# A change to a kernel

A Trainium2 kernel in raw Bass. Each change is traced through the code before it is run; then its result is given, and at the end why.

## The inputs

The reference program's inputs, by name, type and shape:

~~~text
x: float32 [8, 256, 256]
ctx_1024: float32 [8, 256, 256]
L0_xattn_Wq: float32 [256, 256]
L0_xattn_bq: float32 [256]
L0_xattn_Wk: float32 [256, 256]
L0_xattn_bk: float32 [256]
L0_xattn_Wv: float32 [256, 256]
L0_xattn_bv: float32 [256]
L0_xattn_Wo: float32 [256, 256]
L0_xattn_bo: float32 [256]
L0_ffn_router_w1: float32 [256, 128]
L0_ffn_router_w2: float32 [128, 16]
L0_ffn_w1: float32 [16, 256, 512]
L0_ffn_w2: float32 [16, 256, 512]
L0_ffn_w3: float32 [16, 512, 256]
L1_xattn_Wq: float32 [1024, 256]
L1_xattn_bq: float32 [1024]
L1_xattn_Wk: float32 [1024, 256]
L1_xattn_bk: float32 [1024]
L1_xattn_Wv: float32 [1024, 256]
L1_xattn_bv: float32 [1024]
L1_xattn_Wo: float32 [256, 1024]
L1_ffn_router_w: float32 [8, 256]
L1_ffn_w1: float32 [256, 3072]
L1_ffn_w2: float32 [3072, 256]
L2_ffn_ln_gamma: float32 [256]
L2_ffn_ln_beta: float32 [256]
L2_ffn_fc1_q: int32 [256, 1024]
L2_ffn_fc1_scales: float32 [2, 1024]
L2_ffn_fc1_bias: float32 [1024]
L2_ffn_fc2_q: int32 [1024, 256]
L2_ffn_fc2_scales: float32 [8, 256]
L2_ffn_fc2_bias: float32 [256]
L3_xattn_in_proj_weight: float32 [768, 256]
L3_xattn_in_proj_bias: float32 [768]
L3_xattn_out_proj_weight: float32 [256, 256]
L3_xattn_out_proj_bias: float32 [256]
L3_ffn_weight: float32 [256, 256]
L3_ffn_bias: float32 [256]
~~~

## The kernel

This version passes the check below. Parts that the changes do not touch are left out, as marked.

~~~python
from contextlib import ExitStack
import concourse.bass as bass
from concourse import mybir
P = 128
F32 = mybir.dt.float32
F32R = mybir.dt.float32r
I32 = mybir.dt.int32
U32 = mybir.dt.uint32
ALU = mybir.AluOpType
ACT = mybir.ActivationFunctionType
AX = mybir.AxisListType
B, S, D = 8, 256, 256
TILES = B * S // P
KC = D // P
TB = S // P
EPS = 1e-5
BANK = 512
def first(n):
    return isinstance(n, int) and n == 0
def after(engine, sem, n):
    if not (isinstance(n, int) and n <= 0):
        engine.wait_ge(sem, n)
class Chip:
    pass
def norm_stats(nc, dve, src, sem, buf, tile0, n, count, at=0):
    for j in range(n):
        last = nc.vector.bn_stats(buf.stats[:, at + j, :], src[:, tile0 + j, :])
    last.then_inc(sem["stats"], 1)
    dve.wait_ge(sem["stats"], count + 1)
# ... lines 30 to 32 left out
    last.then_inc(sem["aggr"], 1)
    dve.wait_ge(sem["aggr"], count + 1)
    nc.vector.tensor_tensor(buf.veps[:, at:at + n], buf.veps[:, at:at + n], buf.mv[:, at:at + n, 1], ALU.add).then_inc(sem["veps"], 1)
def norm_rstd(nc, pool, chip, sem, buf, n, count, at=0):
    pool.wait_ge(sem["veps"], count + 1)
    nc.gpsimd.tensor_tensor(buf.rstd[:, at:at + n], buf.veps[:, at:at + n], chip.minus_half[:, 0:n], ALU.pow).then_inc(sem["rstd"], 1)
def norm_apply(nc, dve, src, sem, buf, tile0, n, count, out, sem_out, at=0):
    dve.wait_ge(sem["rstd"], count + 1)
# ... lines 41 to 70 left out
    norm_apply(nc, dve, chip.x, sem, chip.early, g * GT, GT, g, chip.early.hn[:, g * GT:(g + 1) * GT, :], sem["hn"], g * GT)
def stage_semaphores(nc, chip, stage, names):
    sems = {name: nc.alloc_semaphore(name=f"{stage}_{name}") for name in names.split()}
    chip.sems.this_stage += sems.values()
    return sems
class SemaphoreReuse:
    def __init__(self):
        self.last_stage, self.this_stage = [], []
    def next_stage(self):
        self.last_stage, self.this_stage = self.this_stage, []
# ... lines 81 to 83 left out
class Bufs:
    pass
def norm_buffers(nc, ctx, stage, n):
    buf = Bufs()
    buf.stats = ctx.enter_context(nc.sbuf_tensor(f"{stage}_stats", [P, n, 6], F32))
    buf.mv = ctx.enter_context(nc.sbuf_tensor(f"{stage}_mv", [P, n, 2], F32))
    buf.veps = ctx.enter_context(nc.sbuf_tensor(f"{stage}_veps", [P, n], F32))
    buf.rstd = ctx.enter_context(nc.sbuf_tensor(f"{stage}_rstd", [P, n], F32))
    return buf
def wide_front(nc, chip, ctx, stage):
    p = Bufs()
    p.at = (nc.sbuf_usable_end - 3 * 4 * KC * S) // 32 * 32
    p.ctxT, p.ctx_hi, p.ctx_lo = (nc.alloc_sbuf_tensor_at(f"{stage}_{name}", [P, KC, S], dt, offset=p.at + 4 * KC * S * i)
                                  for i, (name, dt) in enumerate((("ctxT", F32), ("ctx_hi", F32R), ("ctx_lo", F32R))))
    p.sem = {name: nc.alloc_semaphore(name=f"{stage}_{name}") for name in "ctx ctx_hi ctx_lo ahead".split()}
# ... lines 99 to 105 stand in the diff
    NCH = E // P
    HPC = P // HD
    NU = NCH * TB
    NB = 2
# ... lines 110 to 112 left out
    CPR = BANK // S
    NKQ = NCH // CPR
    NV = TB * E // BANK
# ... lines 116 to 129 left out
    def rows(h):
# ... lines 131 to 138 left out
    with ExitStack() as ctx:
        def sb(name, shape, dt=F32):
            return ctx.enter_context(nc.sbuf_tensor(f"{stage}_{name}", shape, dt))
        def pb(name, shape):
            return ctx.enter_context(nc.psum_tensor(f"{stage}_{name}", shape, F32))
        nb = norm_buffers(nc, ctx, stage, TB)
        hn = sb("hn", [P, TB, D])
        hT_hi, hT_lo = sb("hT_hi", [P, KC, S], F32R), sb("hT_lo", [P, KC, S], F32R)
        ctxT, ctx_hi, ctx_lo = p.ctxT, p.ctx_hi, p.ctx_lo
        fresh = {what: [sb(f"{what}_fresh_{n}", [P, CPR, S], F32R) for n in ("hi", "lo")] for what in "kq"}
# ... lines 149 to 160 left out
        ps_T = [p.banks[2 + i][:, :].rearrange("p (k i s) -> p k i s", k=KC, i=2) for i in range(2)]
# ... lines 162 to 166 left out
        sem = stage_semaphores(nc, chip, stage,
                   "stats aggr veps rstd hn zeros proj0 proj1 out hT_hi hT_lo k_hi k_lo "
                   "q_hi q_lo vb score nmax prob rinv probn T probT pv oT oT_lo Wo_hi Wo_lo xadd wload x x_rest "
                   "k_placed0 k_placed1 k_placed2 k_placed3 q_placed0 q_placed1 q_placed2 q_placed3 e_stats e_aggr e_veps e_rstd e_hn")
        chip.sems.this_stage += p.sem.values()
        sem.update(p.sem)
        e_sem = {name: sem["e_" + name] for name in "stats aggr veps rstd hn".split()}
# ... lines 174 to 199 left out
        def _(sp):
# ... lines 201 to 205 left out
            for s in range(chip.x_early, GROUPS):
# ... lines 207 to 209 left out
            def place(f, what, i, parts=("hi", "lo")):
                sp.wait_ge(sem[what + "_lo"], f * NCH + (i + 1) * CPR)
                hi, lo = fresh[what]
                for half in range(2):
                    own, other = rows(half)
                    heads = slice(2 * CPR * i + half, 2 * CPR * (i + 1), 2)
                    copies = [(k_hi, own, hi), (k_hi, other, hi), (k_lo, own, lo)] if what == "k" else [(q2, own, hi), (q2, other, lo)]
                    for to, at, part in copies if len(parts) == 2 else copies[1:]:
                        sp.dma_start(to[at, heads, :].bitcast(F32), part[own, :, :].bitcast(F32)).then_inc(placed(f, what, i)[0], 16)
            def places(b, more, part=None):
                for s in range(NU):
# ... lines 221 to 223 left out
                    if s == LAG + 2 and part is not None:
                        prefetch.part(sp, sem["wload"], part)
# ... lines 226 to 228 left out
            place(0, "q", 0, parts=("lo",))
            place(0, "k", 1)
            places(0, True)
            n = prefetch.beside(sp, sem["wload"])
            for b in range(1, B - 1):
                places(b, True, b - 1 if b - 1 < prefetch.early_parts else None)
# ... lines 235 to 241 stand in the diff
            def claim(f, name):
                r = order(f).index(name)
                if r >= NPB:
# ... lines 245 to 251 left out
            def front(f, name):
                if name == "hT":
                    pe.wait_ge(sem["hn"], f + 1)
                else:
# ... lines 256 to 259 left out
                    W, W_hi, W_lo = weights[name[0]]
# ... lines 261 to 266 left out
                elif name[0] == "v":
                    half, j = divmod(name[1], TB)
                    passes = [(c, wt, kc) for c, wt in ((ctx_hi, W_hi), (ctx_hi, W_lo), (ctx_lo, W_hi)) for kc in range(KC)]
                    for n, (c, wt, kc) in enumerate(passes):
                        last = nc.tensor.matmul(ps[:, :], c[:, kc, j * P:(j + 1) * P], wt[:, kc, half * BANK:(half + 1) * BANK],
                                                start=(n == 0), stop=(n == len(passes) - 1))
                else:
                    hi, lo = (ctx_hi, ctx_lo) if name[0] == "k" else (hT_hi, hT_lo)
# ... lines 275 to 281 left out
            def scores(b, u):
# ... lines 283 to 291 left out
                last.then_inc(sem["score"], 1)
# ... lines 293 to 363 left out
                nc.vector.tensor_tensor(hT_lo[:, :, :], bank(f, "hT")[:, :].rearrange("p (k s) -> p k s", k=KC), hT_hi[:, :, :].bitcast(F32),
                                        ALU.subtract).then_inc(sem["hT_lo"], 1)
# ... lines 366 to 386 left out
                dve.wait_ge(sem["score"], b * NU + u + 1)
# ... lines 388 to 422 left out
                        norm_apply(nc, dve, chip.x, sem, nb, (b + 1) * TB, TB, b + 1, hn, sem["hn"])
# ... lines 424 to 436 left out
            norm_apply(nc, dve, chip.x, sem, nb, 0, TB, 0, hn, sem["hn"])
# ... lines 438 to 455 left out
        def _(act):
            def context_high(f):
# ... lines 458 to 460 left out
                nc.scalar.copy(ctx_hi[:, :, :], ctxT[:, :, :]).then_inc(sem["ctx_hi"], 1)
            def hT_high(f):
                act.wait_ge(*projected(f, "hT"))
                nc.scalar.copy(hT_hi[:, :, :], bank(f, "hT")[:, :].rearrange("p (k s) -> p k s", k=KC)).then_inc(sem["hT_hi"], 1)
# ... lines 465 to 486 left out
            def keep_probT(b, u):
# ... lines 488 to 491 left out
                nc.scalar.copy(probT[:, c % 2, :, :, qt * P:(qt + 1) * P], ps_T[u % 2][:, :, :, :]).then_inc(sem["probT"], 1)
# ... lines 493 to 516 left out
            def place_first_queries():
                act.wait_ge(sem["q_hi"], CPR)
                for half in range(2):
                    own, other = rows(half)
                    act.dma_start(q2[own, slice(half, 2 * CPR, 2), :].bitcast(F32),
                                  fresh["q"][0][own, :, :].bitcast(F32)).then_inc(placed(0, "q", 0)[0], 16)
            def keep_first_v(i):
                act.wait_ge(*projected(0, ("v", i)))
                half, j = divmod(i, TB)
                nc.scalar.copy(vb[:, j, half * BANK:(half + 1) * BANK], bank(0, ("v", i))[:, :]).then_inc(sem["vb"], 1)
# ... lines 527 to 538 left out
                batch(b, True)
            batch(B - 1, False)
            for u in range(NU - LAG, NU + 1):
                if u < NU:
# ... lines 543 to 548 stand in the diff
            norm_rstd(nc, pool, chip, sem, nb, TB, 0)
            norm_rstd(nc, pool, chip, sem, nb, TB, 1)
            nc.gpsimd.tensor_copy(w.Wo_hi, w.WoT).then_inc(sem["Wo_hi"], 1)
            pool.wait_ge(sem["Wo_hi"], 1)
# ... lines 553 to 557 left out
def narrow_head_attention(nc, chip, stage, w, prefetch, late=(), x_rest=(), linear=None, out=None, start=(), ready=None):
# ... lines 559 to 563 left out
    NT = B * NPAIR
# ... lines 565 to 576 left out
    HALF = 64
# ... lines 578 to 630 left out
    with ExitStack() as ctx:
        def sb(name, shape, dt=F32):
            return ctx.enter_context(nc.sbuf_tensor(f"{stage}_{name}", shape, dt))
        def pb(name, shape):
            return ctx.enter_context(nc.psum_tensor(f"{stage}_{name}", shape, F32))
# ... lines 636 to 641 left out
            hn = sb("hn", [P, TB, D])
# ... lines 643 to 673 left out
        sem = {**stage_semaphores(nc, chip, stage, " ".join(name for name in names.split() if name not in made)), **made}
# ... lines 675 to 687 left out
        def _(sp):
# ... lines 689 to 692 left out
            def place(kind, u, parts=(0, 1, 2)):
                f, c = divmod(u, UPB)
                hi, lo, to = (q_hi, q_lo, qa) if kind == "q" else (k_hi, k_lo, ka)
# ... lines 696 to 731 left out
        def _(pe):
            def project(kind, n):
# ... lines 734 to 740 left out
                    pe.wait_ge(sem["hn"], n + 1)
# ... lines 742 to 745 left out
                elif kind in "qkv":
                    if n == 0:
                        pe.wait_ge(sem["W_lo"], "kqv".index(kind) + 1)
                    _, hi, lo = weights[kind]
# ... lines 750 to 787 left out
                        pe.wait_ge(sem["late"], 16 * len(late))
# ... lines 789 to 793 left out
            def scores_and_shifted(T, t, i):
                o = 1 - i
                now, behind = 0 <= T < NT, 0 <= t < NT
# ... lines 797 to 811 left out
                for half in range(2):
                    if now:
                        rows = slice(i * HALF, i * HALF + K1)
                        last_s = nc.tensor.matmul(ps_s[i][:, half, :], qa[rows, u % RING, j, half * P:(half + 1) * P], ka[rows, u % RING, j, :],
                                                  start=True, stop=True)
                    if behind:
                        rows = slice(o * HALF, o * HALF + K2)
# ... lines 819 to 821 left out
                    last_s.then_inc(sem["score"], 1)
# ... lines 823 to 844 left out
        def _(dve):
            def weights_low(kind):
                W, hi, lo = weights[kind]
                dve.wait_ge(sem["W_hi"], "kqv".index(kind) + 1)
                if kind == "q":
                    nc.vector.tensor_scalar(w.bq, w.bq, SCALE, None, ALU.mult).then_inc(sem["bq"], 1)
                    nc.vector.scalar_tensor_tensor(lo, W, SCALE, hi[:, :, :].bitcast(F32), ALU.mult, ALU.subtract).then_inc(sem["W_lo"], 1)
                else:
                    nc.vector.tensor_tensor(lo, W, hi[:, :, :].bitcast(F32), ALU.subtract).then_inc(sem["W_lo"], 1)
            def hT_low(f):
                dve.wait_ge(sem["hT_hi"], f + 1)
                nc.vector.tensor_tensor(hT_lo[:, :, :], bank("hT", f)[:, :].rearrange("p (k s) -> p k s", k=KC),
                                        hT_hi[:, :, :].bitcast(F32), ALU.subtract).then_inc(sem["hT_lo"], 1)
            def low_part(kind, f):
                lo, hi, bias = (k_lo, k_hi, w.bk) if kind == "k" else (q_lo, q_hi, w.bq)
# ... lines 860 to 884 left out
                dve.wait_ge(sem["score"], 2 * t + i + 1)
# ... lines 886 to 936 left out
                        dve.wait_ge(sem["wload"], 32)
# ... lines 938 to 993 left out
                        after(dve, sem["hTp"], f)
                        norm_apply(nc, dve, chip.x, sem, nb, f * TB, TB, f, hn, sem["hn"])
# ... lines 996 to 1010 left out
        def _(act):
            def weights_high(kind):
                W, hi, lo = weights[kind]
# ... lines 1014 to 1016 left out
                    nc.scalar.activation(hi[:, :, :], W, ACT.Copy, scale=SCALE).then_inc(sem["W_hi"], 1)
                else:
                    nc.scalar.copy(hi[:, :, :], W).then_inc(sem["W_hi"], 1)
# ... lines 1020 to 1024 left out
                act.wait_ge(sem["hTp"], f + 1)
                after(act, sem["qp"], f)
                nc.scalar.copy(hT_hi[:, :, :], bank("hT", f)[:, :].rearrange("p (k s) -> p k s", k=KC)).then_inc(sem["hT_hi"], 1)
# ... lines 1028 to 1061 left out
                    act.wait_ge(sem["late"], 16 * len(late))
# ... lines 1063 to 1109 left out
                        act.dma_start(dst, src).then_inc(sem["late"], 16)
# ... lines 1111 to 1132 left out
                    loads = prefetch(act, sem["wload"])
            act.wait_ge(sem["wload"], 16 * loads)
# ... lines 1135 to 1140 left out
                nc.gpsimd.memset(chip.minus_half[:, :], -0.5).then_inc(sem["consts"], 1)
                nc.gpsimd.memset(vb[:, :, :, :, :], 1.0).then_inc(sem["ones"], 1)
                pool.wait_ge(sem["consts"], 1)
# ... lines 1144 to 1146 left out
                        pool.wait_ge(sem["late"], 16 * len(late))
                    pool.wait_ge(sem["hn"], b + 1)
# ... lines 1149 to 1197 left out
def expert_choice_ffn(nc, chip, stage, w, prefetch, heads, p):
# ... lines 1199 to 1201 left out
    SLOTS = B * CAP // P
# ... lines 1203 to 1206 left out
    with ExitStack() as ctx:
        def sb(name, shape, dt=F32):
            return ctx.enter_context(nc.sbuf_tensor(f"{stage}_{name}", shape, dt))
        def pb(name, shape):
            return ctx.enter_context(nc.psum_tensor(f"{stage}_{name}", shape, F32))
        sb("early", [P, chip.early.words])
        nb, hn = chip.early, chip.early.hn
        E_G = chip.early_groups
        hT = sb("hT", [P, KC, B * S])
# ... lines 1216 to 1229 left out
        rows = hn[:, 0:2 * SLOTS, :].rearrange("p (q s) d -> p q s d", q=2)
        z = hn[:, 2 * SLOTS:4 * SLOTS, :].rearrange("p (q s) d -> p q s d", q=2)
        rowsT_hi, rowsT_lo = (sb(f"rowsT_{n}", [P, KC, SN], F32R) for n in ("hi", "lo"))
# ... lines 1233 to 1236 left out
        W_hi = [w.high, sb("W_hi", [P, 3 * KC * FF], F32R)[:, :]]
        W_lo = w.low
        ps_T, ps_gate, ps_value = p.banks[0:2], p.banks[2:4], p.banks[4:6]
        ps_z = [pb(f"z{i}", [P, 2, D]) for i in range(2)]
        ps_hidden, ps_logit, ps_slot = ps_gate[0], ps_z[0], ps_T[0]
        sem = stage_semaphores(nc, chip, stage,
                   "stats aggr veps rstd hn hTp hT hidden routerT logit top next nmax exp slotp slot "
                   "saved x_saved heads_hi heads_lo rows_due gathered0 gathered1 rowsTp rowsT up gate y y_hi y_lo rowsT_lo W_hi W_lo down weighted added wload raw")
# ... lines 1245 to 1256 left out
                    sp.wait_ge(sem["hn"], g - E_G + 1)
                sp.dma_start(chip.h_rows.rearrange("(t p) d -> p t d", p=P)[:, g * GT:(g + 1) * GT, :],
                             hn[:, g * GT:(g + 1) * GT, :]).then_inc(sem["saved"], 16)
            sp.dma_start(chip.x_rows.rearrange("(t p) d -> p t d", p=P), chip.x[:, :, :]).then_inc(sem["x_saved"], 16)
            def load(e):
                sp.wait_ge(sem["W_lo"], 3 * e)
                sp.dma_start(w.raw, chip.experts_dram[bass.ds(e * P, P), :]).then_inc(sem["raw"], 16)
            load(1)
            prefetch(sp, sem["wload"])
# ... lines 1266 to 1269 left out
            sp.wait_ge(sem["saved"], 16 * GROUPS)
# ... lines 1271 to 1275 left out
        def _(pe):
            def transpose_h(g):
                if g >= E_G:
                    pe.wait_ge(sem["hn"], g - E_G + 1)
                for kc in range(KC):
                    after(pe, sem["hT"], (g - 1) * KC + kc + 1)
                    for j in range(GT):
                        last = nc.tensor.transpose(ps_T[kc][:, j * P:(j + 1) * P], hn[:, g * GT + j, kc * P:(kc + 1) * P], chip.ident[:, :])
                    last.then_inc(sem["hTp"], 1)
            def hidden(g):
                pe.wait_ge(sem["hT"], (g + 1) * KC)
# ... lines 1287 to 1298 left out
                pe.wait_ge(sem["top"], TOP_STEPS)
# ... lines 1300 to 1310 left out
                pe.wait_ge(sem["W_lo"], 3 * (e + 1))
# ... lines 1312 to 1360 left out
            def round_ahead(name, ps):
                what, i = name
                W, W_hi, W_lo = heads[what]
# ... lines 1364 to 1382 left out
        def _(dve):
# ... lines 1384 to 1387 left out
                    op.then_inc(sem["top"], 1)
                    dve.wait_ge(sem["top"], step[0])
# ... lines 1390 to 1406 left out
                last.then_inc(sem["top"], 1)
# ... lines 1408 to 1417 left out
            def low_weights(e, q, n):
                dve.wait_ge(sem["W_hi"], 3 * e + n + 1)
                nc.vector.tensor_tensor(matrix(W_lo[q], n), matrix(w.raw, n), matrix(W_hi[q], n).bitcast(F32), ALU.subtract).then_inc(sem["W_lo"], 1)
# ... lines 1421 to 1452 left out
            def heads_low(n):
                what, kc = HEAD_PIECES[n]
                W, W_hi, W_lo = (m[:, kc, :] for m in heads[what])
# ... lines 1456 to 1481 left out
                norm_apply(nc, dve, chip.x, sem, nb, g * GT, GT, g - E_G, hn[:, g * GT:(g + 1) * GT, :], sem["hn"], g * GT)
# ... lines 1483 to 1491 left out
        def _(act):
            def keep_hT(g):
                for kc in range(KC):
                    act.wait_ge(sem["hTp"], g * KC + kc + 1)
                    nc.scalar.copy(hT[:, kc, g * GN:(g + 1) * GN], ps_T[kc][:, :]).then_inc(sem["hT"], 1)
# ... lines 1497 to 1503 left out
            def high_weights(e, q, n):
                after(act, sem["raw"], 16 * e)
                after(act, sem["down"], 2 * (e - 1))
                nc.scalar.copy(matrix(W_hi[q], n), matrix(w.raw, n)).then_inc(sem["W_hi"], 1)
            def high(e, f):
                act.wait_ge(sem["y"], e * NF + f + 1)
                nc.scalar.copy(y_hi[:, f, :], y[:, f % 2, :]).then_inc(sem["y_hi"], 1)
# ... lines 1511 to 1523 left out
            def heads_high(n):
                what, kc = HEAD_PIECES[n]
                W, W_hi, W_lo = (m[:, kc, :] for m in heads[what])
# ... lines 1527 to 1604 left out
def context_attention(nc, chip, stage, prefetch, w, q):
    with ExitStack() as ctx:
        def sb(name, shape, dt=F32):
            return ctx.enter_context(nc.sbuf_tensor(f"{stage}_{name}", shape, dt))
        def pb(name, shape):
            return ctx.enter_context(nc.psum_tensor(f"{stage}_{name}", shape, F32))
# ... lines 1611 to 1622 left out
        ps_T = pb("T", [P, KC, TB, P])
# ... lines 1624 to 1628 left out
        def _(sp):
# ... lines 1630 to 1638 left out
            for f in range(B):
                context(f)
                if f == B - 4:
                    raw = prefetch.first(sp, sem["raw"])
# ... lines 1643 to 1648 left out
        def _(pe):
            def transpose_h(f):
                pe.wait_ge(sem["hn"], f + 1)
                after(pe, sem["hT"], f)
                for j in range(TB):
                    for kc in range(KC):
                        last = nc.tensor.transpose(ps_h[:, kc, j * P:(j + 1) * P], hn[:, j, kc * P:(kc + 1) * P], chip.ident[:, :])
                last.then_inc(sem["hTp"], 1)
# ... lines 1657 to 1672 left out
            def values(b):
                pe.wait_ge(sem["ctxr"], 16 * (b + 1))
                pe.wait_ge(sem["probT"], b + 1)
                after(pe, sem["xadd"], b)
                for qt in range(TB):
                    for kc in range(KC):
                        last = nc.tensor.matmul(ps_o[:, qt, :], probT[:, kc, qt, :], ctxr[:, b * TB + kc, :], start=(kc == 0), stop=(kc == KC - 1))
                last.then_inc(sem["out"], 1)
# ... lines 1681 to 1693 left out
        def _(dve):
# ... lines 1695 to 1710 left out
            def stats(f):
# ... lines 1712 to 1763 left out
        def _(act):
# ... lines 1765 to 1770 left out
            def keep_hT(f):
                act.wait_ge(sem["hTp"], f + 1)
                after(act, sem["score"], f)
                nc.scalar.mul(hT[:, :, :], ps_h[:, :, :], float(D) ** -0.5).then_inc(sem["hT"], 1)
# ... lines 1775 to 1805 left out
        def _(pool):
            chip.sems.clear_last_stage(nc)
            def pair(f):
# ... lines 1809 to 1819 left out
GT = 4
GN = GT * P
GROUPS = TILES // GT
def quantised_front(nc, chip, ctx, stage, w):
# ... lines 1824 to 1826 left out
    def sb(name, shape, dt=F32):
        return ctx.enter_context(nc.sbuf_tensor(f"{stage}_{name}", shape, dt))
    def pb(name, shape):
        return ctx.enter_context(nc.psum_tensor(f"{stage}_{name}", shape, F32))
    def semaphores(stage, names):
        return {name: nc.alloc_semaphore(name=f"{stage}_{name}") for name in names.split()}
# ... lines 1833 to 1845 left out
    def transpose_h(pe, g):
        pe.wait_ge(sem["hn"], g + 1)
        for kc in range(KC):
            after(pe, sem["hT"], g * KC + kc + 1 - KC)
            for j in range(GT):
                last = nc.tensor.transpose(q.ps_h[kc][:, j * P:(j + 1) * P], q.hn[:, j, kc * P:(kc + 1) * P], chip.ident[:, :])
            last.then_inc(sem["hTp"], 1)
    def dequantise(n):
        raw, scale = ((w.q1, w.s1), (w.q2, w.s2))[n]
        nc.vector.scalar_tensor_tensor(q.W[n][:, :, :], raw, -128.0, scale, ALU.add, ALU.mult).then_inc(sem["dequant"], 1)
    def low_weights(dve, n):
        dve.wait_ge(sem["W_hi"], n + 1)
        nc.vector.tensor_tensor(q.W_lo[n][:, :, :], q.W[n][:, :, :], q.W_hi[n][:, :, :].bitcast(F32), ALU.subtract).then_inc(sem["W_lo"], 1)
# ... lines 1859 to 1870 left out
    def high_weights(act, n):
        act.wait_ge(sem["dequant"], n + 1)
        nc.scalar.copy(q.W_hi[n][:, :, :], q.W[n][:, :, :]).then_inc(sem["W_hi"], 1)
    def keep_hT(act, g):
        for kc in range(KC):
            act.wait_ge(sem["hTp"], g * KC + kc + 1)
            after(act, sem["up"], g * NF)
            nc.scalar.activation(q.hT[:, kc, :], q.ps_h[kc][:, :], ACT.Identity, bias=w.beta[:, kc:kc + 1],
                                 scale=w.gamma[:, kc:kc + 1]).then_inc(sem["hT"], 1)
        for kc in range(KC):
            act.wait_ge(sem["hT"], g * KC + kc + 1)
            nc.scalar.copy(q.hT_hi[:, kc, :], q.hT[:, kc, :]).then_inc(sem["hT_hi"], 1)
# ... lines 1883 to 1885 left out
def narrow_front(nc, chip, stage, w, even, even_parts, odd_parts):
    p = Bufs()
    E, NCH, RING, PPU, HD, HALF = D, D // P, 4, 4, 16, 64
# ... lines 1889 to 1921 left out
    def place(sp, kind, u):
        hi, lo, to = (p.q_hi, p.q_lo, p.qa) if kind == "q" else (p.k_hi, p.k_lo, p.ka)
# ... lines 1924 to 1929 left out
    def transpose_h(pe, f, ps):
        after(pe, sem["hT_lo"], f)
        pe.wait_ge(sem["hn"], f + 1)
        for j in range(TB):
            for kc in range(KC):
                last = nc.tensor.transpose(ps[:, kc * S + j * P:kc * S + (j + 1) * P], p.hn[:, j, kc * P:(kc + 1) * P], chip.ident[:, :])
        last.then_inc(sem["hTp"], 1)
    def project(pe, kind, ps):
# ... lines 1938 to 1943 left out
        _, hi, lo = weights[kind]
# ... lines 1945 to 1950 left out
    def weights_high(act, kind):
        W, hi, lo = weights[kind]
# ... lines 1953 to 1956 left out
    def weights_low(dve, kind):
        W, hi, lo = weights[kind]
# ... lines 1959 to 1985 left out
    def low_part(dve, kind, ps):
        lo, hi, bias = (p.k_lo, p.k_hi, w.bk) if kind == "k" else (p.q_lo, p.q_hi, w.bq)
# ... lines 1988 to 1993 left out
    def stats(dve, f):
        norm_stats(nc, dve, chip.x, sem, p.nb, f * TB, TB, f)
    def rstd(pool, f):
# ... lines 1997 to 2005 left out
def quantised_ffn(nc, chip, stage, w, prefetch, q, p):
# ... lines 2007 to 2009 left out
    with ExitStack() as ctx:
        def sb(name, shape, dt=F32):
            return ctx.enter_context(nc.sbuf_tensor(f"{stage}_{name}", shape, dt))
        def pb(name, shape):
            return ctx.enter_context(nc.psum_tensor(f"{stage}_{name}", shape, F32))
# ... lines 2015 to 2019 left out
        W_hi, W_lo = q.W_hi, q.W_lo
# ... lines 2021 to 2081 left out
        def _(dve):
# ... lines 2083 to 2092 left out
            def group(g):
# ... lines 2094 to 2106 left out
                if g == 0:
                    dve.wait_ge(sem["wload"], LOADS)
# ... lines 2109 to 2128 left out
        def _(act):
            def keep_y(g):
                after(act, sem["down"], 2 * g)
                for f in range(NF):
# ... lines 2133 to 2136 left out
                    nc.scalar.copy(y_hi[:, f, :], y[:, f % 2, :]).then_inc(sem["y_hi"], 1)
# ... lines 2138 to 2140 left out
            act.wait_ge(sem["wload"], LOADS)
# ... lines 2142 to 2145 left out
            q.keep_hT(act, 2)
# ... lines 2147 to 2150 left out
            q.keep_hT(act, 3)
# ... lines 2152 to 2154 left out
        def _(pool):
            chip.sems.clear_last_stage(nc)
# ... lines 2157 to 2165 left out
            for g in range(1, GROUPS):
# ... lines 2167 to 2169 left out
                if g == 1:
                    p.context_low(pool)
                if g == 2:
                    p.rstd(pool, 0)
# ... lines 2174 to 2180 stand in the diff
    NFT = FF // P
    NCH = sum(WIDTHS) // P
    NP = 2 * TILES
    NT = NP + E - 1
# ... lines 2185 to 2191 stand in the diff
        def sb(name, shape, dt=F32):
            return ctx.enter_context(nc.sbuf_tensor(f"{stage}_{name}", shape, dt))
        def pb(name, shape):
            return ctx.enter_context(nc.psum_tensor(f"{stage}_{name}", shape, F32))
# ... lines 2196 to 2202 left out
        score = sb("score", [P, TILES, E])
# ... lines 2204 to 2208 left out
        both = sb("both", [P, TILES, E])
# ... lines 2210 to 2220 left out
        col = sb("col", [P, NP, P], F32R)
        tile_of = sb("tile_of", [P, NP, 2, NT], F32R)
        owned = sb("owned", [P, NT])
        pair = sb("pair", [P, NT])
# ... lines 2225 to 2231 left out
        rows = hn[:, 0:NROW, :]
        rowsT_hi, rowsT_lo = (sb(f"rowsT_{n}", [P, NQ, KC, P], F32R) for n in ("hi", "lo"))
# ... lines 2234 to 2236 left out
        y_hi, y_lo = (sb(f"y_{n}", [P, NQ, NFT, P], F32R) for n in ("hi", "lo"))
        z = sb("z", [P, NZ, D])
        ps_T = [pb(f"T{i}", [P, GN]) for i in range(2)]
        ps_u = [pb(f"u{i}", [P, FF]) for i in range(2)]
        ps_y = [pb(f"y{i}", [P, NFT, P]) for i in range(2)]
        ps_z = [pb(f"z{i}", [P, BANK]) for i in range(2)]
# ... lines 2243 to 2250 stand in the diff
        W2_lo = w.W2_lo.rearrange("p f d -> p (f d)")
        c_col, c_tri = route[:, 0:P], route[:, P:2 * P]
        c_step, c_tile = route[:, 256:272], route[:, 272:272 + NT]
        c_pair = route[:, 311:311 + NP]
# ... lines 2255 to 2257 left out
        def piece(n):
            if n < PIECES // 2:
                cols = slice(n * BANK, (n + 1) * BANK)
                return w.W1[:, :, cols], W1_hi[:, :, cols], W1_lo[:, :, cols]
            c = (n - PIECES // 2) * 4
# ... lines 2263 to 2265 left out
        def _(sp):
            sp.dma_start(route[:, :], chip.route_dram).then_inc(sem["consts"], 16)
            for part in prefetch.late_parts:
                prefetch.part(sp, sem["late"], part)
            sp.wait_ge(sem["cleared"], 1)
            sp.dma_start(chip.pair_rows[PAIRS:PAIRS + P, :], z[:, 0, :]).then_inc(sem["saved"], 16)
            for g in range(GROUPS):
                if g >= E_G:
                    sp.wait_ge(sem["hn"], g - E_G + 1)
                for i in range(2):
                    half = chip.pair_rows[i * B * S:(i + 1) * B * S, :].rearrange("(t p) d -> p t d", p=P)
                    sp.dma_start(half[:, g * GT:(g + 1) * GT, :], hn[:, g * GT:(g + 1) * GT, :]).then_inc(sem["saved"], 16)
        @block.tensor
        def _(pe):
            def transpose_h(g):
                if g >= E_G:
                    pe.wait_ge(sem["hn"], g - E_G + 1)
                for kc in range(KC):
                    after(pe, sem["hT"], (g - 1) * KC + kc + 1)
                    for j in range(GT):
                        last = nc.tensor.transpose(ps_T[kc][:, j * P:(j + 1) * P], hn[:, g * GT + j, kc * P:(kc + 1) * P], chip.ident[:, :])
                    last.then_inc(sem["hTp"], 1)
            def router(g):
                if g < GROUPS - 1:
                    pe.wait_ge(sem["hT"], (g + 1) * KC)
                else:
                    pe.wait_ge(sem["hT"], g * KC + 1)
                    pe.wait_ge(sem["hT_last"], 1)
                for kc in range(KC):
                    last = nc.tensor.matmul(ps_u[g % 2][0:E, :], w.router[:, kc, :], hT[:, g % 2, kc, :], start=(kc == 0), stop=(kc == KC - 1))
# ... lines 2296 to 2301 stand in the diff
            def rank():
                pe.wait_ge(sem["both"], 1)
                pe.wait_ge(sem["cleared"], 2)
                nc.tensor.matmul(ps_total, ones[:, :], both[:, :, :], start=True, stop=True)
                nc.tensor.matmul(ps_rank, c_tri, both[:, :, :], start=True, stop=True).then_inc(sem["rank"], 1)
            def invert():
                for c in range(NP):
                    if c % (NP // EQ) == 0:
                        pe.wait_ge(sem["col"], c // (NP // EQ) + 1)
                    last = nc.tensor.matmul(ps_pair, col[:, c, :], tile_of[:, c, :, :], start=(c == 0), stop=(c == NP - 1))
                last.then_inc(sem["pair"], 1)
            def transpose_rows(t):
                pe.wait_ge(gathered[t % NROW], 16 * (t // NROW + 1))
                for kc in range(KC):
                    last = nc.tensor.transpose(ps_T[t % 2][:, kc * P:(kc + 1) * P], rows[:, t % NROW, kc * P:(kc + 1) * P], chip.ident[:, :])
                last.then_inc(sem["rowsTp"], 1)
            def up(t, at):
                pe.wait_ge(sem["rowsT_lo"], t + 1)
                after(pe, sem["relu"], t - 1)
                for kc in range(KC):
                    for i, (h, W) in enumerate(three(rowsT_hi, rowsT_lo, W1_hi, W1_lo)):
# ... lines 2323 to 2331 left out
            def down(t, at):
                pe.wait_ge(sem["y_lo"], t + 1)
                after(pe, sem["z"], t - 1)
                for f in range(NFT):
                    for i, (h, W) in enumerate(three(y_hi, y_lo, W2_hi, W2_lo)):
# ... lines 2337 to 2344 stand in the diff
            transpose_scores(GROUPS - 1)
            rank()
            invert()
            transpose_rows(0)
            pe.wait_ge(sem["table"], 1)
            pe.wait_ge(sem["W_lo"], W1_PIECES)
            at = {}
            for s in range(NT + 2):
# ... lines 2353 to 2359 left out
                if s == 2:
                    pe.wait_ge(sem["W_lo"], PIECES)
# ... lines 2362 to 2364 left out
        def _(dve):
            step = [0]
            def then(op):
                step[0] += 1
                op.then_inc(sem["top"], 1)
                dve.wait_ge(sem["top"], step[0])
            def keep_scores(g):
                dve.wait_ge(sem["scorep"], g + 1)
                return nc.vector.tensor_copy(score[:, g * GT:(g + 1) * GT, :], ps_y[g % 2][:, :, 0:E])
            def low_weights(n):
                dve.wait_ge(sem["W_hi"], n + 1)
                raw, hi, lo = piece(n)
                nc.vector.tensor_tensor(lo, raw, hi.bitcast(F32), ALU.subtract).then_inc(sem["W_lo"], 1)
# ... lines 2378 to 2393 left out
            def place_pairs():
                a, b = count
                dve.wait_ge(sem["rank"], 1)
                dve.wait_ge(sem["cleared"], 2)
# ... lines 2398 to 2419 left out
            def mark(n):
                cs = slice(n * (NP // EQ), (n + 1) * (NP // EQ))
                return nc.vector.tensor_tensor(col[:, cs, :], digit[:, 0, cs].unsqueeze(2).to_broadcast([P, NP // EQ, P]),
                                               c_col.unsqueeze(1).to_broadcast([P, NP // EQ, P]), ALU.is_equal)
            def tables(ends):
# ... lines 2425 to 2430 left out
                nc.vector.tensor_tensor(unit[:, :], expert[:, :], over[:, :], ALU.add).then_inc(sem["table"], 1)
            def row_numbers():
                dve.wait_ge(sem["pair"], 1)
                then(nc.vector.tensor_tensor(owned[:, :], ps_pair[:, 1, :], c_spare, ALU.mult))
                then(nc.vector.scalar_tensor_tensor(pair[:, :], ps_pair[:, 0, :], float(PAIRS), owned[:, :], ALU.add, ALU.subtract))
                then(nc.vector.tensor_tensor(pair[:, :], pair[:, :], c_spare, ALU.add))
                nc.vector.tensor_scalar(token_row[:, :], pair[:, :], c_zero, None, ALU.min).then_inc(sem["rows"], 1)
                nc.vector.tensor_copy(pair_row[:, :], pair[:, :]).then_inc(sem["rows"], 1)
# ... lines 2439 to 2441 left out
            def low_rows(t):
                dve.wait_ge(sem["rowsT"], t + 1)
                nc.vector.tensor_tensor(rowsT_lo[:, t % NQ, :, :], ps_T[t % 2][:, 0:D].rearrange("p (k s) -> p k s", k=KC),
                                        rowsT_hi[:, t % NQ, :, :].bitcast(F32), ALU.subtract).then_inc(sem["rowsT_lo"], 1)
            def low(t):
                dve.wait_ge(sem["y_hi"], t + 1)
                nc.vector.tensor_tensor(y_lo[:, t % NQ, :, :], ps_y[t % 2][:, :, :], y_hi[:, t % NQ, :, :].bitcast(F32), ALU.subtract).then_inc(sem["y_lo"], 1)
# ... lines 2449 to 2469 stand in the diff
            nc.vector.tensor_tensor(both[:, :, :], onehot[:, 0, :, :], onehot[:, 1, :, :], ALU.add).then_inc(sem["both"], 1)
            shares()
            ends = place_pairs()
            dve.wait_ge(sem["top"], step[0])
            nc.vector.tensor_tensor(tile_of[:, :, 1, :], digit[:, 1, :].unsqueeze(2).to_broadcast([P, NP, NT]),
                                    c_tile.unsqueeze(1).to_broadcast([P, NP, NT]), ALU.is_equal).then_inc(sem["top"], 1)
            step[0] += 1
            for n in range(EQ):
                if n == 0:
                    mark(n)
                    dve.wait_ge(sem["top"], step[0])
                    nc.vector.tensor_tensor(tile_of[:, :, 0, :], tile_of[:, :, 1, :].bitcast(F32), c_pair.unsqueeze(2).to_broadcast([P, NP, NT]),
                                            ALU.mult).then_inc(sem["col"], 1)
                else:
# ... lines 2484 to 2493 stand in the diff
                if s < NT:
                    square(s)
                if s >= 1:
                    low(s - 1)
        @block.scalar
        def _(act):
            def keep_hT(g):
                after(act, sem["routed"], g - 1)
                for kc in range(KC if g < GROUPS - 1 else 1):
                    act.wait_ge(sem["hTp"], g * KC + kc + 1)
                    nc.scalar.copy(hT[:, g % 2, kc, :], ps_T[kc][:, :]).then_inc(sem["hT"], 1)
            def high_weights(n):
                raw, hi, lo = piece(n)
                if n == PIECES - len(prefetch.late_parts):
                    act.wait_ge(sem["late"], 16 * len(prefetch.late_parts))
                nc.scalar.copy(hi, raw).then_inc(sem["W_hi"], 1)
            def keep_rows(t):
                act.wait_ge(sem["rowsTp"], t + 1)
                nc.scalar.copy(rowsT_hi[:, t % NQ, :, :], ps_T[t % 2][:, 0:D].rearrange("p (k s) -> p k s", k=KC)).then_inc(sem["rowsT"], 1)
# ... lines 2513 to 2517 left out
            def high(t):
                act.wait_ge(sem["yTp"], t + 1)
                nc.scalar.copy(y_hi[:, t % NQ, :, :], ps_y[t % 2][:, :, :]).then_inc(sem["y_hi"], 1)
            def keep_z(t):
                act.wait_ge(sem["down"], t + 1)
                after(act, scattered[t % NZ], 16 * (t // NZ))
                nc.scalar.copy(z[:, t % NZ, :], ps_z[t % 2][:, 0:D]).then_inc(sem["z"], 1)
            nc.scalar.activation(inv[:, :], chip.minus_half[:, :], ACT.Sigmoid)
            def keep_scoreT(g):
                act.wait_ge(sem["routed"], g + 1)
                if g == 0:
# ... lines 2529 to 2540 stand in the diff
            for s in range(NT + 2):
                if s < NT:
                    rectify(s)
                if s + 1 < NT:
                    keep_rows(s + 1)
                if 1 <= s <= NT:
                    high(s - 1)
# ... lines 2548 to 2550 left out
        def _(pool):
            chip.sems.clear_last_stage(nc)
            def gather(t):
                after(pool, sem["rowsTp"], t - NROW + 1)
                nc.gpsimd.indirect_dma_start(rows[:, t % NROW, :], None, chip.pair_rows,
# ... lines 2556 to 2561 left out
            nc.gpsimd.memset(z[:, 0, :], 0.0).then_inc(sem["cleared"], 1)
# ... lines 2563 to 2565 left out
            nc.gpsimd.memset(ones[:, :], 1.0).then_inc(sem["cleared"], 1)
            for g in range(E_G, GROUPS):
                norm_rstd(nc, pool, chip, sem, nb, GT, g - E_G, g * GT)
            pool.wait_ge(sem["saved"], 16 * (1 + 2 * GROUPS))
            pool.wait_ge(sem["rows"], 1)
            for t in range(NROW):
                gather(t)
            pool.wait_ge(sem["rows"], 2)
# ... lines 2574 to 2579 left out
def load_heads(a, prefix, E, at, parts, high=None):
# ... lines 2581 to 2603 left out
    rows = lambda name: a[prefix + name].rearrange("(k p) e -> p k e", p=P)
# ... lines 2605 to 2607 left out
    def fetch(sp, sem, late=True):
# ... lines 2609 to 2615 left out
def load_quantised(a, at, parts):
# ... lines 2617 to 2628 left out
    prefetch = Weights()
    prefetch.first = lambda sp, sem: fetch(sp, sem, [(w.q1, a["L2_q1"].rearrange("(k p) f -> p k f", p=P)), (w.s1, a["L2_s1"].partition_broadcast(P)),
# ... lines 2631 to 2651 left out
def load_top2(a, at, parts, high):
# ... lines 2653 to 2665 left out
    prefetch = Weights()
    prefetch.behind = lambda sp, sem: fetch(sp, sem, [(w.W1, a["L1_W1"].rearrange("(k p) f -> p k f", p=P))])
    W2 = a["L1_W2"].rearrange("(f p) d -> p f d", p=P)
    each = NF // (B - 2)
    prefetch.part = lambda sp, sem, i: fetch(sp, sem, [(w.W2[:, i * each:(i + 1) * each, :], W2[:, i * each:(i + 1) * each, :])])
    prefetch.early_parts = 4
    prefetch.late_parts = range(4, B - 2)
    prefetch.beside = lambda sp, sem: fetch(sp, sem, [
# ... lines 2674 to 2685 left out
def build(nc, a, out):
    with ExitStack() as ctx:
        def sb(name, shape, dt=F32):
            return ctx.enter_context(nc.sbuf_tensor(name, shape, dt))
# ... lines 2690 to 2693 left out
        chip.sems = SemaphoreReuse()
# ... lines 2695 to 2703 left out
        chip.x_back = [nc.alloc_semaphore(name=f"x_back{s}") for s in range(GROUPS)]
        chip.y_back = [nc.alloc_semaphore(name=f"y_back{b}") for b in range(B)]
# ... lines 2706 to 2712 left out
        chip.landed = [nc.alloc_semaphore(name=f"landed{s}") for s in range(GROUPS)]
        chip.z_last = area_odd[:, 9216:9216 + GROUPS * D].rearrange("p (s d) -> p s d", d=D)
        chip.scattered = [nc.alloc_semaphore(name=f"scattered{k}") for k in range(4)]
# ... lines 2716 to 2725 left out
        w3, fetch3 = load_top2(a, area_odd, odd_parts, even_parts)
# ... lines 2727 to 2729 left out
        w2, fetch2 = load_heads(a, "L1_", 1024, area_even, even_parts, odd_parts)
# ... lines 2731 to 2733 left out
        rows = lambda name: a["L0_" + name].rearrange("(k p) e -> p k e", p=P)
        start = [("k_raw", w0.WkT, rows("WkT")), ("k_raw", w0.bk, a["L0_bk"]), ("x_first", chip.x[:, 0:TB, :], x_tiles[:, 0:TB, :]),
                 ("q_raw", w0.WqT, rows("WqT")), ("ident", chip.ident[:, :], a["ident"]), ("q_raw", w0.bq, a["L0_bq"]), ("v_raw", w0.WvT, rows("WvT"))]
        stages = [lambda: narrow_head_attention(nc, chip, "a0", w0, fetch1, w0.late, [(chip.x[:, TB:2 * TB, :], x_tiles[:, TB:2 * TB, :]),
                                                                                               (chip.x[:, 2 * TB:, :], x_tiles[:, 2 * TB:, :])],
                                                start=start),
# ... lines 2740 to 2747 stand in the diff
        ahead = []
        behind, between = [], ExitStack()
        def front2():
# ... lines 2751 to 2756 stand in the diff
            return ahead[0]
        with ExitStack() as shared:
            fronts = []
            def front5():
                if not fronts:
                    fronts.append(quantised_front(nc, chip, shared, "f5", w5))
                return fronts[0]
            for stage in stages[:-1]:
                chip.sems.next_stage()
                stage()
        chip.sems.next_stage()
        stages[-1]()
def arrays_of(i):
# ... lines 2770 to 2773 left out
    def heads(prefix, Wq, Wk, Wv, Wo, bq, bk, bv, bo):
        E = Wq.shape[0]
        hd = E // 16
        if hd == 16:
            chunk, half, d, pair = np.meshgrid(np.arange(E // P), np.arange(2), np.arange(hd), np.arange(4), indexing="ij")
            order = ((2 * (4 * chunk + pair) + half) * hd + d).reshape(-1)
# ... lines 2780 to 2823 left out
~~~

## The check

Each version is built for the chip and then run in the instruction-level simulator with its race detector on. The run must end, and the outputs must be finite and agree with the reference within bounds. A version can fail by a data race, a semaphore race, a deadlock, NaN or inf, wrong values, a read of memory that it has not written, or a refusal by the build. The simulator fills memory that was never written with NaN and refuses most reads of bytes that still belong to an earlier tile. The race detector takes semaphore waits and drains, with what follows from them, as order. Queue order serves between TensorE's matmuls and transposes, except in the row-tile case below; on another engine it does not order a compute instruction's write after an earlier compute instruction's read, whatever the distance. It also counts as data races, when nothing orders them, two engines on one PSUM bank and 32-partition quadrant, reads included; two matmuls from different row tiles of one tiling mode into one bank and quadrant; and two Pool instructions in which different Q7 cores both read or both write the same 16 partitions, the cores being counted from each operand's start partition. A wait on an engine's compute instruction covers its earlier compute instructions. Most reads of SBUF or PSUM bytes last written under another tensor's name are refused, padding included.

## Change 1, to the kernel above

~~~diff
--- before.py
+++ after.py
@@ -99,7 +99,7 @@
     p.rounds = [("k", 0), ("v", 0), ("v", 1), ("k", 1), ("v", 2), ("v", 3)]
     p.banks = [ctx.enter_context(nc.psum_tensor(f"{stage}_bank{i}", [P, BANK], F32)) for i in range(6)]
     return p
-def head_attention(nc, chip, stage, w, prefetch, p):
+def head_attention(nc, chip, stage, w, prefetch, p, first_weights):
     H, HD = 16, 64
     SCALE = HD ** -0.5
     E = H * HD
@@ -235,7 +235,7 @@
             n += prefetch.early_parts
             places(B - 1, False)
             sp.wait_ge(sem["vb"], B * NV)
-            n += prefetch.behind(sp, sem["wload"])
+            prefetch.behind(sp, first_weights.sem["W1"])
             sp.wait_ge(sem["wload"], 16 * n)
         @block.tensor
         def _(pe):
@@ -543,6 +543,8 @@
                     keep_probT(B - 1, u)
                 if u % TB == 0:
                     keep_output(B - 1, u // TB - 1)
+            for n in range(len(first_weights.pieces)):
+                first_weights.high(act, n)
         @block.gpsimd
         def _(pool):
             chip.sems.clear_last_stage(nc)
@@ -2174,7 +2176,18 @@
                     p.rstd(pool, 1)
             for f in range(2, 6):
                 p.rstd(pool, f)
-def top2_experts(nc, chip, stage, w, prefetch):
+def top2_front(nc, stage, w):
+    t = Bufs()
+    t.sem = {name: nc.alloc_semaphore(name=f"{stage}_{name}") for name in ("W1", "W_hi", "W_lo")}
+    t.pieces = [[W[:, :, n * BANK:(n + 1) * BANK] for W in (w.W1, w.W1_hi, w.W1_lo)] for n in range(6)]
+    def high(act, n):
+        if n == 0:
+            act.wait_ge(t.sem["W1"], 16)
+        raw, hi, lo = t.pieces[n]
+        nc.scalar.copy(hi, raw).then_inc(t.sem["W_hi"], 1)
+    t.high = high
+    return t
+def top2_experts(nc, chip, stage, w, prefetch, first_weights):
     WIDTHS = [256] * 4 + [512] * 4
     E = len(WIDTHS)
     FF = max(WIDTHS)
@@ -2185,7 +2198,6 @@
     NROW, NZ, NQ = 6, 4, 2
     PIECES = 12
     W1_PIECES = PIECES // 2
-    WITH_GROUPS = 2 * GROUPS
     EQ = 4
     PAIRS = 2 * B * S
     with ExitStack() as ctx:
@@ -2243,8 +2255,10 @@
         ps_rank, ps_total = (ps_z[1][:, k * P:(k + 1) * P].rearrange("p (t e) -> p t e", e=E) for k in range(2))
         ps_pair = ps_y[0][:, :, :].rearrange("p f s -> p (f s)")[:, 0:2 * NT].rearrange("p (k t) -> p k t", k=2)
         sem = stage_semaphores(nc, chip, stage,
-                   "consts late cleared stats aggr veps rstd hn saved hTp hT routed score top both rank W_hi W_lo col pair rows table "
+                   "consts late cleared stats aggr veps rstd hn saved hTp hT routed score top both rank col pair rows table "
                    "gathered0 gathered1 gathered2 gathered3 gathered4 gathered5 hT_last scoreT scorep rowsTp rowsT rowsT_lo up relu sq yTp y_hi y_lo down z")
+        chip.sems.this_stage += first_weights.sem.values()
+        sem.update(first_weights.sem)
         gathered = [sem[f"gathered{k}"] for k in range(NROW)]
         scattered = chip.scattered
         W1_hi, W1_lo = w.W1_hi, w.W1_lo
@@ -2296,6 +2310,7 @@
                 last.then_inc(sem["routed"], 1)
             def transpose_scores(g):
                 pe.wait_ge(sem["scoreT"], g + 1)
+                after(pe, sem["score"], g - 1)
                 for j in range(GT):
                     last = nc.tensor.transpose(ps_y[g % 2][:, j, :], scoreT[:, g % 2, j * P:(j + 1) * P], chip.ident[:, :])
                 last.then_inc(sem["scorep"], 1)
@@ -2337,8 +2352,10 @@
                         last = nc.tensor.matmul(ps_z[t % 2][:, 0:D], h[:, t % NQ, f, :], W[:, bass.ds(at * (2 * D) + f * D, D)],
                                                 start=(f == 0 and i == 0), stop=(f == NFT - 1 and i == 2))
                 last.then_inc(sem["down"], 1)
+            transpose_h(0)
             for g in range(GROUPS):
-                transpose_h(g)
+                if g + 1 < GROUPS:
+                    transpose_h(g + 1)
                 router(g)
                 if g > 0:
                     transpose_scores(g - 1)
@@ -2449,21 +2466,20 @@
             for g in range(E_G, GROUPS):
                 norm_stats(nc, dve, chip.x, sem, nb, g * GT, GT, g - E_G, g * GT)
                 norm_apply(nc, dve, chip.x, sem, nb, g * GT, GT, g - E_G, hn[:, g * GT:(g + 1) * GT, :], sem["hn"], g * GT)
+            keep_scores(0).then_inc(sem["score"], 1)
             low_weights(0)
+            dve.wait_ge(sem["hTp"], GROUPS * KC)
+            dve.wait_ge(sem["routed"], GROUPS - 2)
+            nc.vector.tensor_copy(hT[:, 1, 1, :], ps_T[1][:, :]).then_inc(sem["hT_last"], 1)
             low_weights(1)
-            keep_scores(0)
+            keep_scores(1).then_inc(sem["score"], 1)
             low_weights(2)
             low_weights(3)
-            keep_scores(1).then_inc(sem["score"], 1)
-            dve.wait_ge(sem["hTp"], GROUPS * KC)
-            nc.vector.tensor_copy(hT[:, 1, 1, :], ps_T[1][:, :]).then_inc(sem["hT_last"], 1)
+            keep_scores(2).then_inc(sem["score"], 1)
             low_weights(4)
-            low_weights(5)
-            keep_scores(2)
-            low_weights(6)
             keep_scores(3).then_inc(sem["score"], 1)
             dve.wait_ge(sem["consts"], 16)
-            dve.wait_ge(sem["score"], 2)
+            dve.wait_ge(sem["score"], GROUPS)
             choose(0)
             then(nc.vector.scalar_tensor_tensor(rest[:, :, :], onehot[:, 0, :, :], -4.0, score[:, :, :], ALU.mult, ALU.add))
             choose(1)
@@ -2484,10 +2500,11 @@
                     mark(n).then_inc(sem["col"], 1)
             tables(ends)
             row_numbers()
-            for n in range(WITH_GROUPS - 1, PIECES - 1):
+            for n in range(5, 9):
                 low_weights(n)
             low_rows(0)
-            low_weights(PIECES - 1)
+            for n in range(9, PIECES):
+                low_weights(n)
             for s in range(NT + 1):
                 if s + 1 < NT:
                     low_rows(s + 1)
@@ -2529,12 +2546,14 @@
                     act.wait_ge(sem["cleared"], 1)
                 after(act, sem["scorep"], g - 1)
                 nc.scalar.activation(scoreT[0:E, g % 2, :], ps_u[g % 2][0:E, :], ACT.Sigmoid).then_inc(sem["scoreT"], 1)
+            keep_hT(0)
             for g in range(GROUPS):
-                keep_hT(g)
-                for n in (2 * g, 2 * g + 1):
-                    high_weights(n)
+                if g + 1 < GROUPS:
+                    keep_hT(g + 1)
                 keep_scoreT(g)
-            for n in range(WITH_GROUPS, PIECES):
+                if g > 0:
+                    high_weights(W1_PIECES + g - 1)
+            for n in range(W1_PIECES + GROUPS - 1, PIECES):
                 high_weights(n)
             act.wait_ge(sem["table"], 1)
             keep_rows(0)
@@ -2740,8 +2759,8 @@
                   lambda: expert_choice_ffn(nc, chip, "f1", w1, fetch2, {"k": (w2.WkT, w2.Wk_hi, w2.Wk_lo), "q": (w2.WqT, w2.Wq_hi, w2.Wq_lo),
                                                                          "v": (w2.WvT, w2.Wv_hi, w2.Wv_lo), "bq": w2.bq, "scale": 64 ** -0.5,
                                                                          "loads": 16 * (5 + len(w2.late))}, front2()),
-                  lambda: (head_attention(nc, chip, "a2", w2, fetch3, front2()), between.close()),
-                  lambda: top2_experts(nc, chip, "f3", w3, fetch3),
+                  lambda: (head_attention(nc, chip, "a2", w2, fetch3, front2(), front3()), between.close()),
+                  lambda: top2_experts(nc, chip, "f3", w3, fetch3, front3()),
                   lambda: context_attention(nc, chip, "a4", prefetch5, w5, front5()),
                   lambda: quantised_ffn(nc, chip, "f5", w5, fetch6, front5(), front6()),
                   lambda: narrow_head_attention(nc, chip, "a6", w6, fetch7, linear=w7, out=out, ready=front6())]
@@ -2751,6 +2770,11 @@
             if not behind:
                 behind.append(wide_front(nc, chip, between, "a2f"))
             return behind[0]
+        sorted_front = []
+        def front3():
+            if not sorted_front:
+                sorted_front.append(top2_front(nc, "f3f", w3))
+            return sorted_front[0]
         def front6():
             if not ahead:
                 ahead.append(narrow_front(nc, chip, "a6f", w6, area_even, even_parts, odd_parts))
~~~

### Trace

1. The hunks, in diff order.
- `head_attention` gains `first_weights`.
- SP in that stage sends the W1 load to `first_weights.sem["W1"]` instead of `wload`, and no longer adds it to `n`.
- ACT in that stage ends with six `first_weights.high(act, n)`.
- `top2_front` is new: semaphores W1, W_hi, W_lo, six piece views and `high`. `top2_experts` takes it as an argument.
- `WITH_GROUPS` goes. W_hi and W_lo leave the stage list and come from the front.
- PE `transpose_scores` gains `after(pe, sem["score"], g - 1)`, and `transpose_h` runs one group ahead.
- DVE reorders low pieces, score copies and the `hT_last` copy, with one `score` increment per group.
- ACT runs `keep_hT` one group ahead and makes only pieces 6 to 11.
- `front3` is built in `build` and passed to both stages.

2. The W1 load. `prefetch.behind` fetches a list of one pair, `(w.W1, ...)`, so one DMA adds 16. `high` at n=0 waits `t.sem["W1"], 16`. The SP total was `n` = beside + early_parts (4) + behind; the last term now goes to another semaphore and leaves `n`, so the `wload` wait matches. SP does not wait for W1, but ACT in the same block does, so nothing remains in flight at the end.

3. Does W1 land on live bytes? The load is still issued after `sp.wait_ge(sem["vb"], B * NV)`, at the same place. Its timing and target are unchanged.

4. The early writes of `W1_hi`. The six copies read `w.W1[:, :, n*512:(n+1)*512]` and write the same columns of `w.W1_hi`, now in the attention stage. Which bytes does `W1_hi` cover? `load_top2(a, area_odd, odd_parts, even_parts)` takes a `high` argument, and `load_heads` for w2 uses area_even, so `W1_hi` plausibly lies over w2's area. The lines that place it are left out. At that point on ACT, all `keep_probT` and `keep_output` calls are issued and W1 has landed, which follows every `vb`. The copies therefore come after the last V evacuation. The Wo operands of the last output projection can still be in use. The printed lines show no overlap between Wo and `W1_hi`; this remains the open risk.

5. Names and shapes. `W1` has 6 × 512 = 3072 columns, and `piece(n)` for n < 6 gives the same slices. The old `high_weights` used the same `nc.scalar.copy(hi, raw)`, so fp32r rounding and operands are legal. `W1_hi` is written under its own name by ACT, and read by DVE in the next stage.

6. Semaphore life. `front3()` first runs as an argument of `head_attention`, inside the stage call, by which time `front3` is defined. The three semaphores join `this_stage` only in `top2_experts`. The clear of the earlier stage's list in f3 therefore does not touch them; they are cleared one stage later. W_hi enters f3 at 6 and ACT goes on to 12. All increments come from ACT, and all DVE waits are `W_hi >= n + 1`. One semaphore is new in total.

7. High pieces in f3. g=1,2,3 gives `W1_PIECES + g - 1` = 6, 7, 8; then `range(9, 12)`. All of 6 to 11 occur once, in order. `late_parts` is range(4, 6), so the wait stands at n = 10, inside the last loop, and W2 parts 4 and 5 are pieces 10 and 11. Parts 0 to 3 were awaited by SP through `wload`.

8. Low pieces on DVE. 0; 1; 2, 3; 4; then 5 to 8; then 9 to 11: twelve in all. PE waits W_lo >= 6 before the first `up` and 12 at s=2. Before 9 to 11 DVE runs `low_rows(0)`, which needs `rowsT` from ACT `keep_rows(0)`, which needs `transpose_rows(0)`, issued by PE before its W_lo wait. No cycle arises.

9. PE and ACT by hand.
- PE: h(0), h(1), router(0), h(2), router(1), scores(0), h(3), router(2), scores(1), router(3), scores(2), scores(3).
- ACT: hT(0), hT(1), scoreT(0), hT(2), scoreT(1), hT(3) half, scoreT(2), scoreT(3).
- h(1) waits hT >= 1 and 2, from hT(0). hT(2) waits routed >= 1, router(0), and hTp 5 and 6, from h(2). hT(3) waits routed >= 2, from router(1), which needs hT >= 4, from hT(1). h(3) waits hT 5 and 6, from hT(2). Every producer stands earlier on its queue without depending on the waiter.

10. Does router(2) overwrite ps_u[0] before ACT reads scoreT(0)? PE passes scores(0), which waits scoreT >= 1, before router(2). Likewise scores(1) waits scoreT >= 2 before router(3). These waits close it. For slots of `scoreT`, scoreT(2) waits scorep >= 1 and scoreT(3) waits scorep >= 2.

11. The `hT_last` copy. It writes `hT[:, 1, 1, :]`, which router(1) read. `dve.wait_ge(sem["routed"], GROUPS - 2)` is routed >= 2, so router(1) has finished. It reads ps_T[1] after hTp >= 8, while ACT reads only ps_T[0] for group 3: separate banks. Router(3) waits hT >= 7 and `hT_last`, so later `transpose_rows` comes after both reads.

12. Can DVE block PE here? keep_scores(0) needs scorep >= 1: scores(0), which comes before h(3). Then hTp 8 comes from h(3). The copy then precedes keep_scores(1), and router(3) obtains `hT_last` without needing any later DVE result. scores(2) needs score >= 1, already given, and scores(3) needs score >= 2, given by keep_scores(1) after scorep >= 2. No deadlock.

13. ps_y banks. scores(2) writes ps_y[0], whose reader keep_scores(0) is covered by score >= 1; scores(3) writes ps_y[1], covered by score >= 2. The Trainium skill's PSUM page says two engines in one bank and quadrant collide, reads included; alternate banks plus these waits keep PE and DVE apart. DVE then waits `score` = 4, which its four increments reach, before `choose(0)`. `invert` in ps_y[0] follows `both`, thus keep_scores(2).

14. The reordered schedule closes on every count. The riskiest access is the early write of `W1_hi`, ordered behind W1's arrival and thus after all `vb`; an overlap with Wo data would race, but no printed line shows one. The forecast is a pass with that reservation.

Verdict before the run: it passes the check (chance of passing: 74 in 100).

### Result

The version passed the check. It also gave the right result on a Trainium2 chip.

## Why change 1 passed

A near version failed with a data race:

~~~text
PsumBankConflict: PSUM bank conflict (core 0): PE WRITE(f3_y1) and the earlier DVE READ(f3_y1) both use PSUM bank 5, partitions 0-31, and nothing orders them: the earlier instruction is DVE instruction #1561 and engine PE is only synchronized with DVE instructions through #1559.
Prior Instruction I-13276 : DVE TensorCopy wait:S[f3_scorep]>=2 out=[dt.float32@f3_score_set+32:[[128, 128], [1, 32]]] in=[dt.float32@f3_y1_set:[[512, 128], [128, 4], [1, 8]]]  update:S[f3_score]++1
[cut]
~~~

From that version to this one:

~~~diff
--- before.py
+++ after.py
@@ -2311,4 +2311,5 @@
             def transpose_scores(g):
                 pe.wait_ge(sem["scoreT"], g + 1)
+                after(pe, sem["score"], g - 1)
                 for j in range(GT):
                     last = nc.tensor.transpose(ps_y[g % 2][:, j, :], scoreT[:, g % 2, j * P:(j + 1) * P], chip.ident[:, :])
@@ -2466,5 +2467,5 @@
                 norm_stats(nc, dve, chip.x, sem, nb, g * GT, GT, g - E_G, g * GT)
                 norm_apply(nc, dve, chip.x, sem, nb, g * GT, GT, g - E_G, hn[:, g * GT:(g + 1) * GT, :], sem["hn"], g * GT)
-            keep_scores(0)
+            keep_scores(0).then_inc(sem["score"], 1)
             low_weights(0)
             dve.wait_ge(sem["hTp"], GROUPS * KC)
@@ -2475,9 +2476,9 @@
             low_weights(2)
             low_weights(3)
-            keep_scores(2)
+            keep_scores(2).then_inc(sem["score"], 1)
             low_weights(4)
             keep_scores(3).then_inc(sem["score"], 1)
             dve.wait_ge(sem["consts"], 16)
-            dve.wait_ge(sem["score"], 2)
+            dve.wait_ge(sem["score"], GROUPS)
             choose(0)
             then(nc.vector.scalar_tensor_tensor(rest[:, :, :], onehot[:, 0, :, :], -4.0, score[:, :, :], ALU.mult, ALU.add))
~~~

The easiest place to break was the reuse of `ps_y[g % 2]`. PE's `transpose_scores(g)` writes the bank that DVE's `keep_scores(g - 2)` read. The wait on `scoreT` orders PE only behind ACT, not behind that DVE copy. The line that holds it is `after(pe, sem["score"], g - 1)`. With `keep_scores(g)` adding one to `score` each time, scores(2) waits for 1 (copy 0 done) and scores(3) waits for 2 (copy 1 done). At g = 0 and 1 the count is at most 0, so no wait is emitted.

The near version lacks that line, and `keep_scores(0)` and `keep_scores(2)` carry no increment there. Its message names a PE write of `f3_y1`, bank 5, against a DVE TensorCopy that waits `f3_scorep` >= 2 and writes `f3_score` at offset 32, which is GT × E = 4 × 8. That is `keep_scores(1)`; the PE write is likely `transpose_scores(3)`. PE was known to be behind DVE only through #1559, the read being #1561.

The rule comes from the check and the message, and the Trainium skill's PSUM page agrees: different engines on one bank and quadrant must be ordered, reads included. `dve.wait_ge(sem["score"], GROUPS)` then matches four increments.

The trace in hindsight. The forecast was right. Step 13 decided it, with the waits of step 12: score >= 1 covers the copy of group 0 and score >= 2 that of group 1.

Step 6's "One semaphore is new in total" is a net count, and it holds: `top2_front` allocates three, but W_hi and W_lo moved there out of the stage's list, and only W1 is a new name.



Steps 3 and 4 rested on left-out lines for the placement of `W1` and `W1_hi`. The pass settles the doubt over Wo in the simulator, and the chip's right result agrees with it.

To carry over. When a change runs PE's transposes further ahead of the DVE copies that empty two alternating PSUM banks, check that waits order each write behind the copy two groups back, through that copy's increment or that of a later DVE compute instruction.
